# A change to a kernel

A Trainium2 kernel in raw Bass. Each change is traced through the code before it is run; then its result is given, and at the end why.

## The inputs

The reference program's inputs, by name, type and shape:

~~~text
x: float32 [32, 56, 128]
ctx_1024: float32 [32, 1500, 128]
L0_attn_w_qkv: float32 [128, 384]
L0_attn_proj_matrix: float32 [16, 8, 32]
L0_attn_w_out: float32 [128, 128]
L0_attn_b_out: float32 [128]
L0_xattn_Wq: float32 [128, 128]
L0_xattn_bq: float32 [128]
L0_xattn_Wk: float32 [128, 128]
L0_xattn_bk: float32 [128]
L0_xattn_Wv: float32 [128, 128]
L0_xattn_bv: float32 [128]
L0_xattn_Wo: float32 [128, 128]
L0_xattn_bo: float32 [128]
L0_ffn_W1: float32 [128, 512]
L0_ffn_b1: float32 [512]
L0_ffn_quantum_phases: float32 [512]
L0_ffn_quantum_weights_real: float32 [512]
L0_ffn_quantum_weights_imag: float32 [512]
L0_ffn_W2: float32 [512, 128]
L0_ffn_b2: float32 [128]
~~~

## The kernel

This version passes the check below. Parts that the changes do not touch are left out, as marked.

~~~python
from contextlib import ExitStack
import numpy as np
import concourse.bass as bass
from concourse import mybir
F32 = mybir.dt.float32
F16 = mybir.dt.float16
ALU = mybir.AluOpType
ACT = mybir.ActivationFunctionType
AX = mybir.AxisListType
P = 128
B, N, D = 32, 56, 128
S = 1500
H, HD = 16, 8
FEAT = 32
FF = 512
SLOT = 64
QUADS = B // 8
QT = 8 * SLOT
G = 4
GC = 4 * N
HQ = H * N
KP = 125
KT = S // KP
KC = 3
CH = S // KC
MB = HQ // P
NM = MB * KC
ROWS = 97
SHIFT = 64.0
PBUF = 4
RING = 3
KVW = 33
SCALE = float(HD) ** -0.5
EPS = 1e-5
ROUND = 1.5 * 2.0 ** 23
INV2PI = float(1.0 / (2.0 * np.pi))
TWO_PI_BELOW = 6.283185
C1 = 6.28125
C2 = 0.0019350051879882812
C3 = float(2.0 * np.pi - C1 - C2)
PACK = {}
_at = 0
for _name, _w in (("ident", P), ("wqT", P), ("wkT", P), ("wv", P), ("proj", H * FEAT), ("w_out", P),
                  ("WqT", P), ("bq", 1), ("maskKV", 32), ("rows", 3 * P),
                  ("WkT", P), ("WvT", P), ("WoT", P), ("WoSlots", 4 * P), ("selA", P),
                  ("selB", P), ("maskQ", 4), ("maskM", H), ("W1", FF), ("W2", FF),
                  ("bk", 1), ("bv", 1), ("b1", 4), ("theta", 4), ("wr", 4), ("wi", 4)):
    PACK[_name] = (_at, _w)
    _at += _w
PACKW = _at
PACK_FIRST = PACK["WkT"][0]
def wait_past(engine, semaphore, count):
    if not isinstance(count, int) or count > 0:
        engine.wait_ge(semaphore, count)
def settle(engine, counter):
    engine.nop().then_inc(counter, 1)
STORE_ORDER = (0, 1, 3, 2)
END_SLOT = 2
X2T_STEPS = (2, 4, 6)
FBUF = 4
PROJECT_LAG = 5
AHEAD = 2
ROOT_UNIT = 4
M_COUNTS = (2, 2, 3, 2, 3, 2, 3, 2, 2)
V_STEPS, T_STEPS, Y_STEP = (0, 2, 4), (8, 9, 10), 6
T1_AFTER = (10, 12, 14)
X_STEP = 11
TAIL = [("K", c) for c in range(KC)]
def unit_plan(u):
    steps = [[] for _ in range(KT)]
    m = 0
    for t, count in enumerate(M_COUNTS, start=1):
        for _ in range(count):
            steps[t].append(("M", m))
            m += 1
    for i, t in enumerate(V_STEPS):
        steps[t].append(("V", i))
    for i, t in enumerate(T_STEPS):
        steps[t].append(("T", i))
    steps[X_STEP].append(("X", 0))
    steps[0].insert(0, ("R", 0))
    if u == 0:
        steps[Y_STEP].insert(0, ("Y", 0))
    return steps
def ring_slots():
    rounds = [[unit for step in unit_plan(u) for unit in step] + TAIL for u in range(2)]
    first, second = len(rounds[0]), len(rounds[1])
    skip = -(first + second) % RING
    return [{unit: k % RING for k, unit in enumerate(rounds[0])},
            {unit: (first + k + (skip if unit in TAIL else 0)) % RING for k, unit in enumerate(rounds[1])}]
def early_bank(kind, i):
    if kind == "K1":
        return 4 + i
    order = [("T", c) for c in range(KC)] + [("K", c) for c in range(KC)] + [("V", c) for c in range(KC)]
    for j in range(NM):
        order += [("M", j)] + ([("T1", T1_AFTER.index(j))] if j in T1_AFTER else [])
    return 2 + (order + [("X", 0)]).index((kind, i)) % 4
def build(nc, ctx_dram, x_dram, pack_dram, out_dram):
    with ExitStack() as stack:
        pack = stack.enter_context(nc.sbuf_tensor("pack", [P, PACKW], F32))
        def w(name):
            at, width = PACK[name]
            return pack[:, at:at + width]
        row_at = PACK["rows"][0]
        shared = {
            "pack": pack, "w": w, "ident": w("ident"), "wslots": w("WoSlots").rearrange("p (s n) -> p s n", s=4),
# ... lines 107 to 110 left out
        for name, shape in (("eps", [P, 1]), ("b2_all", [P, P]), ("x_all", [P, QUADS, 4 * D]),
                            ("u_bias", [P, 4]), ("s_coef", [P, 4])):
            shared[name] = stack.enter_context(nc.sbuf_tensor(name, shape, F32))
        psum = stack.enter_context(nc.psum_tensor("psum", [P, 8, 512], F32))
        shared["psum"], shared["banks"] = psum, [psum[:, i, :] for i in range(8)]
        decoder_block(nc, ctx_dram, x_dram, pack_dram, out_dram, shared)
def ln_stats(dve, src, stats, mv, sems, q):
    stats_done, var_ready, settled = sems
    for p in range(4):
        last = dve.bn_stats(stats[:, p, :], src[:, p * D:(p + 1) * D])
    last.then_inc(stats_done, 1)
    dve.wait_ge(stats_done, q + 1)
    settle(dve, settled)
    for p in range(4):
        last = dve.bn_aggr(mv[:, p, :], stats[:, p, :])
    last.then_inc(var_ready, 1)
def ln_apply(dve, src, dst, mv, std, rstd, std_ready, rstd_ready, q):
    dve.wait_ge(std_ready, q + 1)
    dve.reciprocal(rstd[:, :], std[:, :]).then_inc(rstd_ready, 1)
    dve.wait_ge(rstd_ready, q + 1)
    for p in range(4):
        last = dve.tensor_scalar(dst[:, p * D:(p + 1) * D], src[:, p * D:(p + 1) * D],
                                 mv[:, p, 0:1], rstd[:, p:p + 1], ALU.subtract, ALU.mult)
    return last
def decoder_block(nc, ctx_dram, x_dram, pack_dram, out_dram, m):
    pack, w, ident, eps, b2_all, wslots = (m[k] for k in ("pack", "w", "ident", "eps", "b2_all", "wslots"))
    x_all, psum, banks, u_bias, s_coef = (m[k] for k in ("x_all", "psum", "banks", "u_bias", "s_coef"))
    x_pairs = x_all[:, :, :].rearrange("p q (a d) -> p (q a) d", a=4)
    TPB = 8
    slots = ring_slots()
    plans = [unit_plan(0), unit_plan(1)]
    with ExitStack() as stack:
        def sb(name, shape, dt=F32):
            return stack.enter_context(nc.sbuf_tensor(name, shape, dt))
        def sem(name):
            return stack.enter_context(nc.semaphore(name))
        wqp, wkp = sb("wqp", [P, H * FEAT]), sb("wkp", [P, H * FEAT])
        WkH, WkL = sb("WkH", [P, P], F16), sb("WkL", [P, P], F16)
        WvH, WvL = sb("WvH", [P, P], F16), sb("WvL", [P, P], F16)
        ones = sb("ones", [P, P])
        eps_z = sb("eps_z", [P, 1])
# ... lines 152 to 166 left out
        x1T = sb("x1T", [P, QT])
        qh = sb("qh", [P, B * SLOT], F16)
        ql = sb("ql", [P, B * SLOT], F16)
        q_stack = sb("q_stack", [96, G, B * SLOT], F16)
        stats, mv = sb("stats", [P, 4, 6]), sb("mv", [P, 4, 2])
        std, rstd = sb("std", [P, 4]), sb("rstd", [P, 4])
# ... lines 173 to 178 left out
        split_hi, split_done = sem("split_hi"), sem("split_done")
        c_step, turns_in, sin_done = sem("c_step"), sem("turns_in"), sem("sin_done")
        xq_ready, xres_ready, xT_ps, xT_sb = sem("xq_ready"), sem("xres_ready"), sem("xT_ps"), sem("xT_sb")
        feat_ps, feat_act, feat_done = sem("feat_ps"), sem("feat_act"), sem("feat_done")
        v_ps, v_sb, kv_ps, kv_sb = sem("v_ps"), sem("v_sb"), sem("kv_ps"), sem("kv_sb")
        at_ps, den_done, rden_done, aT_done = sem("at_ps"), sem("den_done"), sem("rden_done"), sem("aT_done")
        yo_ps, xr_done = sem("yo_ps"), sem("xr_done")
        ln1_stats, ln1_var, ln1_std, ln1_rstd = sem("ln1_stats"), sem("ln1_var"), sem("ln1_std"), sem("ln1_rstd")
        x1_done, x1_kept = sem("x1_done"), sem("x1_kept")
        x1T_ps, x1T_sb, q_ps, qh_done, ql_done = (sem("x1T_ps"), sem("x1T_sb"), sem("q_ps"), sem("qh_done"),
                                                  sem("ql_done"))
        q_stacked = sem("q_stacked")
        sp_settled, pool_settled, dve_settled = sem("sp_settled"), sem("pool_settled"), sem("dve_settled")
        mask_kv = w("maskKV").rearrange("p (e a c) -> p e a c", e=1, a=1).to_broadcast([P, 2, 8, 32])
        x_view = x_dram.rearrange("(a e) n d -> e n a d", e=2)
        c_in = sb("c_in", [P, 2, KT * D])
        c_hl = sb("c_hl", [P, 2 * KT, D], F16)
        cT = sb("cT", [P, 2 * KT, P], F16)
        kh, kl = sb("kh", [P, S], F16), sb("kl", [P, S], F16)
        k_stack = [sb(f"k_stack{i}", [P, G, S + 4], F16) for i in range(2)]
        q_diag = [sb(f"q_diag{i}", [P, HQ], F16) for i in range(2)]
        q_max = [sb(f"q_max{i}", [P, HQ], F16) for i in range(2)]
        v_ext = [sb(f"v_ext{i}", [P, KT, G, 48]) for i in range(2)]
        probs = sb("probs", [P, PBUF, HQ])
        mx = sb("mx", [P, NM])
        mrow = sb("mrow", [P, MB])
        m16, mT = sb("m16", [P, MB], F16), sb("mT", [MB, P], F16)
        ident16 = sb("ident16", [P, P], F16)
        o_sb = sb("o_sb", [P, 2, GC])
        r_sb = sb("r_sb", [P, 2, GC])
        o_n = sb("o_n", [P, 4, 2, SLOT])
        c_loaded, c_hi, c_split = [sem("c_loaded0"), sem("c_loaded1")], sem("c_hi"), sem("c_split")
        ready = {k: sem(f"unit_{k}") for k in "TKVMXRY"}
        cT_done, kh_done, kl_done, v_done, mx_done = (sem("cT_done"), sem("kh_done"), sem("kl_done"),
                                                      sem("v_done"), sem("mx_done"))
        m_fold, m_cast, m_ready, m_placed = sem("m_fold"), sem("m_cast"), sem("m_ready"), sem("m_placed")
        qd_ready, qm_ready, k_stacked = sem("qd_ready"), sem("qm_ready"), sem("k_stacked")
        s_ready, p_ready, pv_done = sem("s_ready"), sem("p_ready"), sem("pv_done")
        o_copied, r_inv, o_ready, y_added = sem("o_copied"), sem("r_inv"), sem("o_ready"), sem("y_added")
        init, o_zeroed = sem("init"), sem("o_zeroed")
        INIT = 2 + 6
        relu_buf = probs[:, :, :].rearrange("p b n -> p (b n)")[:, 0:4 * 512].rearrange("p (u n) -> p u n", u=4)
        x2T = kf
# ... lines 222 to 236 left out
        UNITS = QUADS * G
        LAST = QUADS - 1
        W1, W2 = w("W1"), w("W2").rearrange("p (g n) -> p g n", g=G)
        out_view = out_dram.rearrange("(q p e) n d -> q e n p d", q=QUADS, e=2)
        X2T_BANK, F_BANKS = banks[5], (banks[4], banks[7])
# ... lines 242 to 244 left out
        O = banks[7]
        PER = {"T": 3, "K": 3, "V": 3, "M": NM, "X": 1, "R": 1, "Y": 1}
        DONE = {"T": cT_done, "K": kl_done, "V": v_done, "M": mx_done, "X": m_ready, "R": r_inv, "Y": y_added}
        with nc.Block() as block:
            @block.sync
            def _(sp):
                sp.dma_start(pack[:, 0:PACK_FIRST], pack_dram[:, 0:PACK_FIRST]).then_inc(pack_first, 16)
                sp.wait_ge(x_zeroed, 1)
                for e in range(2):
                    sp.dma_start(x_pairs[SLOT * e:SLOT * e + N, 0:4, :], x_view[e, :, 0:4, :]
                                 ).then_inc(x_first, 16)
                sp.dma_start(pack[:, PACK_FIRST:], pack_dram[:, PACK_FIRST:]).then_inc(pack_rest, 16)
                for e in range(2):
                    sp.dma_start(x_pairs[SLOT * e:SLOT * e + N, 4:, :], x_view[e, :, 4:, :]
                                 ).then_inc(x_rest, 16)
                def load(n, buf):
                    src = ctx_dram[bass.ds(n, 1), :, :].rearrange("o (p t) d -> p (o t d)", t=KT)
                    sp.dma_start(c_in[0:KP, buf, :], src).then_inc(c_loaded[buf], 16)
                load(0, 0)
                load(1, 1)
                def stack_q(q):
                    sp.wait_ge(ql_done, q + 1)
                    settle(sp, sp_settled)
                    wait_past(sp, q_stacked, q * 192)
                    if not isinstance(q, int):
                        settle(sp, sp_settled)
                    for c, part in enumerate((qh, ql, qh)):
                        for g in range(G):
                            sp.dma_start(q_stack[32 * c:32 * c + 32, g, bass.ds(q * QT, QT)],
                                         part[32 * g:32 * g + 32, bass.ds(q * QT, QT)]).then_inc(q_stacked, 16)
                stack_q(0)
                with sp.Fori(1, QUADS - 1) as q:
                    stack_q(q)
                def stack_k(n, u):
                    sp.wait_ge(kl_done, (n + 1) * KC)
                    settle(sp, sp_settled)
                    for c, part in enumerate((kh, kh, kl)):
                        for g in range(G):
                            sp.dma_start(k_stack[u][32 * c:32 * c + 32, g, 0:S],
                                         part[32 * g:32 * g + 32, :]).then_inc(k_stacked, 16)
                def place_m(n, u):
                    sp.wait_ge(m_ready, n + 1)
                    settle(sp, sp_settled)
                    sp.dma_start(q_diag[u][96:97, :].rearrange("o (r c) -> o r c", c=P), mT[:, :]).then_inc(m_placed, 16)
# ... lines 289 to 295 left out
                def body(b, u, stage2, load4):
                    if load4:
                        sp.wait_ge(c_split, b + 3)
                        settle(sp, sp_settled)
                        load(b + 4, u)
                    if stage2:
                        wait_past(sp, s_ready, b * KT)
                        settle(sp, sp_settled)
                        stack_k(b + 1, 1 - u)
                        place_m(b + 1, 1 - u)
# ... lines 306 to 312 left out
                for count, q in enumerate(STORE_ORDER):
                    sp.wait_ge(out_ready, count + 1)
                    for e in range(2):
                        sp.dma_start(out_view[q, e, :, :, :],
                                     x_all[SLOT * e:SLOT * e + N, q, :].rearrange("r (p d) -> r p d", p=4)
                                     ).then_inc(stored, 16)
                sp.wait_ge(stored, QUADS * 32)
            @block.gpsimd
            def _(pool):
# ... lines 322 to 326 left out
                def x_quad(q):
                    return x_all[:, bass.ds(q, 1), :].rearrange("p o n -> p (o n)")
                def copy_x(q):
                    if isinstance(q, int) and q == 0:
                        pool.wait_ge(x_first, 32)
                    else:
                        pool.wait_ge(x_rest, 32)
                        pool.wait_ge(xT_ps, q)
                        settle(pool, pool_settled)
                    nc.gpsimd.tensor_copy(xq[:, :], x_quad(q)).then_inc(xq_ready, 1)
                def add_b_out(q):
                    if isinstance(q, int) and q == 0:
                        pool.wait_ge(row_done, 2)
                    else:
                        pool.wait_ge(xr_done, q)
                        settle(pool, pool_settled)
                    nc.gpsimd.tensor_tensor(
                        xres[:, :].rearrange("p (a d) -> p a d", a=4), x_quad(q).rearrange("p (a d) -> p a d", a=4),
                        b_all[:, :].rearrange("p (o d) -> p o d", o=1).to_broadcast([P, 4, D]),
                        ALU.add).then_inc(xres_ready, 1)
                def keep_x1(q):
                    pool.wait_ge(x1_done, q + 1)
                    pool.wait_ge(xres_ready, q + 1)
                    settle(pool, pool_settled)
                    nc.gpsimd.tensor_copy(x_all[:, bass.ds(q, 1), :].rearrange("p o n -> p (o n)"),
                                          x1[:, :]).then_inc(x1_kept, 1)
                def split(n, buf, half):
                    pool.wait_ge(c_loaded[buf], half * 16 + 16)
                    settle(pool, pool_settled)
                    src = c_in[0:KP, buf, :].rearrange("p (t d) -> p t d", t=KT)
                    nc.gpsimd.tensor_copy(c_hl[0:KP, 0:KT, :], src).then_inc(c_hi, 1)
                    pool.wait_ge(c_hi, n + 1)
                    nc.gpsimd.tensor_tensor(c_hl[0:KP, KT:2 * KT, :], src, c_hl[0:KP, 0:KT, :],
                                            ALU.subtract).then_inc(c_split, 1)
                def diag_q(n, u):
                    q = q_stack[0:96, :, bass.ds(n * SLOT, N)].rearrange("p g (o n) -> p g o n", o=1)
                    nc.gpsimd.tensor_tensor(
                        q_diag[u][0:96, :].rearrange("p (g h n) -> p g h n", g=G, h=4),
                        q.to_broadcast([96, G, 4, N]),
                        w("maskQ")[0:96, :].rearrange("p (o h e) -> p o h e", o=1, e=1).to_broadcast([96, G, 4, N]),
                        ALU.mult).then_inc(qd_ready, 1)
                def max_q(n, u):
                    q = qh[:, bass.ds(n * SLOT, N)].rearrange("p (o n) -> p o n", o=1)
                    nc.gpsimd.tensor_tensor(
                        q_max[u][:, :].rearrange("p (h n) -> p h n", h=H), q.to_broadcast([P, H, N]),
                        w("maskM").rearrange("p (h o) -> p h o", o=1).to_broadcast([P, H, N]),
                        ALU.mult).then_inc(qm_ready, 1)
                copy_x(0)
                add_b_out(0)
                pool.wait_ge(c_zeroed, 1)
                split(0, 0, 0)
                copy_x(1)
                with pool.Fori(1, QUADS - 1) as q:
                    copy_x(q + 1)
                    add_b_out(q)
                    keep_x1(q - 1)
                add_b_out(QUADS - 1)
                keep_x1(QUADS - 2)
                pool.wait_ge(init, INIT)
                pool.wait_ge(q_stacked, 192)
                pool.wait_ge(pack_rest, 16)
                max_q(0, 0)
                diag_q(0, 0)
                pool.wait_ge(ready["T"], 3)
                split(1, 1, 0)
                max_q(1, 1)
                keep_x1(QUADS - 1)
                pool.wait_ge(ready["T"], 6)
                split(2, 0, 1)
                pool.wait_ge(q_stacked, 192 * QUADS)
                def body(b, pair, u, s1, s2, s3):
                    if s2:
                        wait_past(pool, s_ready, b * KT)
                        settle(pool, pool_settled)
                        diag_q(b + 1, 1 - u)
                    if s1:
                        pool.wait_ge(ready["M"], (b + 1) * NM)
                        settle(pool, pool_settled)
                        max_q(b + 2, u)
                    if s3:
                        pool.wait_ge(ready["T"], b * 3 + 9)
                        split(b + 3, 1 - u, pair + 1 + u)
                for b in range(2):
                    body(b, 0, b, True, True, True)
# ... lines 411 to 415 left out
                def add_b2(q):
                    pool.wait_ge(x2T_ps, q + 1)
                    xs = x_all[:, q, :].rearrange("p (a d) -> p a d", a=4)
                    nc.gpsimd.tensor_tensor(xs, xs, b2_all[:, :].rearrange("p (o d) -> p o d", o=1
                                                                           ).to_broadcast([P, 4, D]),
                                            ALU.add).then_inc(x2b_done, 1)
                for q in range(LAST):
# ... lines 423 to 429 left out
            def _(act):
# ... lines 431 to 435 left out
                def x_T(q):
                    act.wait_ge(xT_ps, q + 1)
                    nc.scalar.copy(xT[:, :], banks[0]).then_inc(xT_sb, 1)
                def front(q, back, ahead):
                    act.wait_ge(v_ps, q + 1)
                    for e in range(2):
                        rows = slice(SLOT * e, SLOT * e + SLOT)
                        nc.scalar.copy(v_s[rows, :, e, 0:32], banks[0][rows, :].rearrange("p (a c) -> p a c", c=32)
                                       ).then_inc(v_sb, 1)
                    for u in range(8):
# ... lines 446 to 458 left out
                def denominators(q):
                    act.wait_ge(at_ps, q + 1)
                    nc.scalar.activation(den[:, :], banks[7], ACT.Identity, bias=eps_z[:, 0:1]).then_inc(den_done, 1)
                def root(q):
                    act.wait_ge(ln1_var, q + 1)
                    nc.scalar.activation(std[:, :], mv[:, :, 1], ACT.Sqrt, bias=eps[:, 0:1]).then_inc(ln1_std, 1)
                def x1_T(q):
                    act.wait_ge(x1T_ps, q + 1)
                    nc.scalar.copy(x1T[:, :], banks[1]).then_inc(x1T_sb, 1)
                def q_hi(q):
                    act.wait_ge(q_ps, q + 1)
                    nc.scalar.activation(qh[:, bass.ds(q * QT, QT)], banks[1], ACT.Identity,
                                         bias=w("bq")).then_inc(qh_done, 1)
                def exp(b, t):
                    act.wait_ge(s_ready, b * KT + t + 1)
                    wait_past(act, pv_done, b * KT + t - PBUF + 1)
                    nc.scalar.activation(probs[0:KP, t % PBUF, :].rearrange("p (a c) -> p a c", a=2),
                                         scores[t % 2][0:KP, :, 0:2 * GC], ACT.Exp, scale=SCALE).then_inc(p_ready, 1)
                def v_copy(n, i, u, bank):
                    act.wait_ge(ready["V"], n * 3 + i + 1)
                    nc.scalar.copy(v_ext[u][0:KP, 4 * i:4 * i + 4, :, 8:40],
                                   bank[0:KP, :].rearrange("p (t j c) -> p t j c", t=4, j=G)).then_inc(v_done, 1)
                def m_copy(n, bank):
                    act.wait_ge(ready["X"], n + 1)
                    wait_past(act, m_placed, n * 16)
                    nc.scalar.copy(mT[:, :], bank.bitcast(F16)[0:MB, 0:P]).then_inc(m_ready, 1)
                def k_hi(n, i, bank):
                    act.wait_ge(ready["K"], n * 3 + i + 1)
                    if i == 0:
                        wait_past(act, ready["M"], n * NM)
                        wait_past(act, k_stacked, n * 192)
                    nc.scalar.activation(kh[:, i * CH:(i + 1) * CH], bank[:, 0:CH], ACT.Identity,
                                         bias=w("bk")).then_inc(kh_done, 1)
# ... lines 492 to 508 left out
                for i in range(KC):
                    act.wait_ge(ready["T"], KC + i + 1)
                    nc.scalar.copy(cT[:, i * TPB:(i + 1) * TPB, :],
                                   banks[early_bank("T1", i)].bitcast(F16).rearrange("p (t k) -> p t k", t=TPB)
# ... lines 513 to 532 left out
                def root_f(k, lo, hi, count):
                    act.wait_ge(ln_var[k], count)
                    nc.scalar.activation(std_f[:, k, lo:hi], mv_f[:, k, lo:hi, 1], ACT.Sqrt,
                                         bias=eps[:, 0:1]).then_inc(ln_std[k], 1)
                def x2_T(q):
                    act.wait_ge(x2T_ps, q + 1)
                    nc.scalar.copy(x2T[:, q, :], X2T_BANK).then_inc(x2T_sb, 1)
# ... lines 540 to 547 left out
                def turn(k):
                    act.wait_ge(h_ps, k + 1)
                    nc.scalar.activation(turns[:, k % FBUF, :], banks[k % G], ACT.Identity,
                                         bias=u_bias[:, k % G:k % G + 1], scale=0.1 * INV2PI).then_inc(turns_ready, 1)
# ... lines 552 to 567 left out
            def _(pe):
                pe.wait_ge(pack_first, 16)
                for i, name in enumerate(("wqT", "wkT")):
                    nc.tensor.matmul(banks[2 + i], w(name), w("proj"), start=True, stop=True).then_inc(fold_ps, 1)
                pe.wait_ge(consts, 3)
                nc.tensor.matmul(banks[4][:, 0:P], ones[0:1, :], m["b_out_row"], start=True, stop=True)
# ... lines 574 to 577 left out
                def x_T(q):
                    pe.wait_ge(xq_ready, q + 1)
                    for p in range(4):
                        last = nc.tensor.transpose(banks[0][:, p * P:(p + 1) * P], xq[:, p * D:(p + 1) * D], ident)
                    last.then_inc(xT_ps, 1)
                def values(q):
                    pe.wait_ge(xT_sb, q + 1)
                    for p in range(4):
                        last = nc.tensor.matmul(banks[0][:, p * P:(p + 1) * P], xT[:, p * P:(p + 1) * P], w("wv"),
                                                start=True, stop=True)
                    last.then_inc(v_ps, 1)
                def features(q, u):
                    wait_past(pe, feat_act, q * 8 + u - 3)
                    if u < 4:
                        mm = nc.tensor.matmul(banks[2 + u], xT[:, u * P:(u + 1) * P], wkp[:, :], start=True, stop=True)
                    else:
                        mm = nc.tensor.matmul(banks[u - 2], wqp[:, (u - 4) * P:(u - 3) * P], xT[:, :], start=True,
                                              stop=True)
                    mm.then_inc(feat_ps, 1)
                def key_values(q, i):
# ... lines 598 to 603 left out
                    for p in (2 * i, 2 * i + 1):
                        for g in range(G):
                            last = nc.tensor.matmul(banks[6 + p % 2][:, 2 * KVW * g:2 * KVW * (g + 1)],
                                                    kf[:, p, g * P:(g + 1) * P],
                                                    v_s[:, p * G + g, :, :].rearrange("p e c -> p (e c)"),
                                                    start=True, stop=True)
                    last.then_inc(kv_ps, 1)
                def attend(q):
                    pe.wait_ge(feat_done, q * 8 + 8)
                    pe.wait_ge(kv_sb, q * 2 + 2)
                    for p in range(4):
                        for e in range(2):
                            tok = slice(p * P + SLOT * e, p * P + SLOT * e + SLOT)
                            for bank, sums in ((banks[6], kvn), (banks[7], kvd)):
                                for g in range(G):
                                    last = nc.tensor.matmul(bank[32 * g:32 * g + 32, tok],
                                                            sums[:, p // 2, p % 2, 2 * g + e, :], qf[:, g, tok],
                                                            start=True, stop=True)
                    last.then_inc(at_ps, 1)
                def out_projection(q):
                    pe.wait_ge(aT_done, q + 1)
                    for p in range(4):
                        last = nc.tensor.matmul(banks[1][:, p * P:(p + 1) * P], aT[:, p * P:(p + 1) * P], w("w_out"),
                                                start=True, stop=True)
                    last.then_inc(yo_ps, 1)
                def x1_T(q):
                    pe.wait_ge(x1_done, q + 1)
                    for p in range(4):
                        last = nc.tensor.transpose(banks[1][:, p * P:(p + 1) * P], x1[:, p * D:(p + 1) * D], ident)
                    last.then_inc(x1T_ps, 1)
                def queries(q):
                    pe.wait_ge(x1T_sb, q + 1)
                    nc.tensor.matmul(banks[1], w("WqT"), x1T[:, :], start=True, stop=True).then_inc(q_ps, 1)
                def front(q, back, ahead):
                    values(q)
# ... lines 639 to 659 left out
                def unit(kind, i, n, u, bank, before):
                    if before is not None:
                        held, j, k = before
                        pe.wait_ge(DONE[held], k * PER[held] + j + 1)
                    if kind == "T":
                        if i == 0:
                            pe.wait_ge(c_split, n + 1)
                        out = bank.bitcast(F16).rearrange("p (t k) -> p t k", t=TPB)
                        for j in range(TPB):
                            last = nc.tensor.transpose(out[:, j, :], c_hl[:, i * TPB + j, :], ident16[:, :])
                    elif kind == "K":
                        if i == 0:
                            pe.wait_ge(cT_done, n * 3 + 3)
                        for k, (wt, part) in enumerate(((WkH, 0), (WkH, KT), (WkL, 0))):
                            last = nc.tensor.matmul(bank[:, 0:CH], wt[:, :],
                                                    cT[:, part + 4 * i:part + 4 * i + 4, 0:KP],
                                                    start=(k == 0), stop=(k == 2))
                    elif kind == "V":
                        for j in range(4):
                            for k, (part, wt) in enumerate(((0, WvH), (KT, WvH), (0, WvL))):
                                last = nc.tensor.matmul(bank[:, j * P:(j + 1) * P], cT[:, part + 4 * i + j, :],
                                                        wt[:, :], start=(k == 0), stop=(k == 2))
                    elif kind == "M":
                        r, c = divmod(i, KC)
                        if i == 0:
                            pe.wait_ge(kh_done, n * KC + KC)
                            pe.wait_ge(qm_ready, n + 1)
                        last = nc.tensor.matmul(bank[:, 0:CH], q_max[u][:, r * P:(r + 1) * P],
                                                kh[:, c * CH:(c + 1) * CH], start=True, stop=True)
                    elif kind == "X":
                        pe.wait_ge(m_cast, n + 1)
                        last = nc.tensor.transpose(bank.bitcast(F16)[0:MB, 0:P], m16[:, :], ident16[:, :])
                    elif kind == "R":
                        pe.wait_ge(o_copied, n + 1)
                        nc.tensor.matmul(bank[:, 0:3 * N], w("selA"), o_sb[:, u, 0:3 * N], start=True, stop=True)
                        last = nc.tensor.matmul(bank[:, 3 * N:GC], w("selB"), o_sb[:, u, 3 * N:GC], start=True,
                                                stop=True)
                    else:
                        pe.wait_ge(o_ready, n * 2 + 2)
                        for s in range(4):
                            last = nc.tensor.matmul(bank[:, 0:D], o_n[:, s, :, :].rearrange("p e n -> p (e n)"),
                                                    wslots[:, s, :], start=(s == 0), stop=(s == 3))
                    last.then_inc(ready[kind], 1)
                def score(b, t, u):
                    if t == 0:
                        pe.wait_ge(k_stacked, (b + 1) * 16 * 12)
                        pe.wait_ge(qd_ready, b + 1)
                        pe.wait_ge(m_placed, (b + 1) * 16)
                    wait_past(pe, p_ready, b * KT + t - 1)
                    for g in range(G):
                        last = nc.tensor.matmul(scores[t % 2][:, g // 2, (g % 2) * GC:(g % 2 + 1) * GC],
                                                k_stack[u][0:ROWS, g, t * KP:t * KP + P],
                                                q_diag[u][0:ROWS, g * GC:(g + 1) * GC], start=True, stop=True)
                    last.then_inc(s_ready, 1)
                def pv(b, t, u):
# ... lines 715 to 718 left out
                    for j in range(G):
                        at = j * GC
                        nc.tensor.matmul(O[32 * j:32 * j + 32, 0:3 * N], v_ext[u][0:KP, t, j, 0:32],
                                         probs[0:KP, t % PBUF, at:at + 3 * N], start=(t == 0), stop=(t == KT - 1),
                                         skip_group_check=True)
                    for j in range(G):
                        at = j * GC
                        last = nc.tensor.matmul(O[32 * j:32 * j + 16, 3 * N:GC], v_ext[u][0:KP, t, j, 32:48],
                                                probs[0:KP, t % PBUF, at + 3 * N:at + GC], start=False,
                                                stop=(t == KT - 1), skip_group_check=True)
                    last.then_inc(pv_done, 1)
                def body(b, pair, u, s1, s2, before):
                    held = [("X", 0, b)] * RING
                    for c in range(KC):
                        if s2:
                            held[slots[1 - u]["K", c]] = ("K", c, b + 1)
                    def go(kind, i):
                        n = {"T": b + 2, "K": b + 2, "R": b - 1, "Y": pair - 1}.get(kind, b + 1)
                        if {"T": s1, "K": s1, "R": before, "Y": before}.get(kind, s2):
                            slot = slots[u][kind, i]
                            unit(kind, i, n, u if kind in "TK" else 1 - u, ring[slot], held[slot])
                            held[slot] = (kind, i, n)
                    lag = 1 if s2 else 3
                    for t in range(KT):
                        score(b, t, u)
                        if not s2 and t in X2T_STEPS:
                            x2_T(X2T_STEPS.index(t))
                        half = (len(plans[u][t]) + 1) // 2
                        for kind, i in plans[u][t][:half]:
                            go(kind, i)
                        if t >= lag:
                            pv(b, t - lag, u)
                        for kind, i in plans[u][t][half:]:
                            go(kind, i)
                    for c in range(KC):
                        go("K", c)
                        if c < lag:
                            pv(b, KT - lag + c, u)
                def x2_T(q):
                    pe.wait_ge(x2_done, q + 1)
                    wait_past(pe, x2T_sb, q)
                    for p in range(4):
                        last = nc.tensor.transpose(X2T_BANK[:, p * P:(p + 1) * P], x_all[:, q, p * D:(p + 1) * D],
                                                   ident)
                    last.then_inc(x2T_ps, 1)
                def hidden(k):
                    q, g = divmod(k, G)
                    if g == 0:
                        pe.wait_ge(x2T_sb, q + 1)
                    wait_past(pe, z_ready, k - G + 1)
                    nc.tensor.matmul(banks[g], W1[:, g * P:(g + 1) * P], x2T[:, q, :], start=True,
                                     stop=True).then_inc(h_ps, 1)
                def project(k):
                    q, g = divmod(k, G)
                    pe.wait_ge(hid_ready, k + 1)
                    if g == 0:
                        wait_past(pe, y_done, q - 1)
                    for p in range(4):
                        last = nc.tensor.matmul(F_BANKS[q % 2][:, p * P:(p + 1) * P],
                                                hid[q % 2][:, g, p * P:(p + 1) * P], W2[:, g, :],
                                                start=(g == 0 and p == 0), stop=(g == G - 1), skip_group_check=True)
                    if g == G - 1:
                        last.then_inc(f_ps, 1)
                def early(kind, n, units):
                    for i in units:
                        bank = early_bank(kind, i)
                        unit(kind[0], i, n, n, banks[bank], held[bank])
                        held[bank] = (kind[0], i, n)
# ... lines 787 to 790 left out
                pe.wait_ge(feat_act, QUADS * 8)
                early("T", 0, range(KC))
                nc.tensor.matmul(banks[0][0:1, 0:P], w("bv"), w("WoT"), start=True, stop=True).then_inc(row_ps, 1)
                x1_T(QUADS - 2)
                early("K", 0, [0])
                queries(QUADS - 2)
                early("K", 0, range(1, KC))
                early("V", 0, range(KC))
                early("M", 0, range(0, 4))
                attend(QUADS - 1)
# ... lines 801 to 810 left out
                early("X", 0, [0])
                early("K1", 1, range(KC))
                pe.wait_ge(ql_done, QUADS)
                pe.wait_ge(row_done, 3)
# ... lines 815 to 834 left out
            def _(dve):
                dve.memset(v_s[:, :, :, :], 0.0).then_inc(v_zeros, 1)
                dve.wait_ge(v_zeros, 1)
                for e in range(2):
                    dve.memset(v_s[SLOT * e:SLOT * e + N, :, e, 32:33], 1.0).then_inc(v_ones, 1)
                dve.memset(k_stack[0][96:97, :, :], SHIFT).then_inc(init, 1)
                dve.wait_ge(row_ps, 1)
# ... lines 842 to 845 left out
                def feature(q, u):
                    dve.wait_ge(feat_act, q * 8 + u + 1)
                    if u == 0:
                        wait_past(dve, kv_ps, q * 2)
                    if u == 4:
                        wait_past(dve, at_ps, q)
                    dst = kf[:, u, :] if u < 4 else qf[:, u - 4, :]
                    dve.scalar_tensor_tensor(dst, e_buf[:, u % 4, :], 1.0, relu_buf[:, u % 4, :], ALU.min,
                                             ALU.add).then_inc(feat_done, 1)
                def residual(q):
                    dve.wait_ge(yo_ps, q + 1)
                    dve.wait_ge(xres_ready, q + 1)
                    dve.tensor_tensor(xr[:, :], banks[1], xres[:, :], ALU.add).then_inc(xr_done, 1)
                    dve.wait_ge(xr_done, q + 1)
                    ln_stats(dve, xr, stats, mv, (ln1_stats, ln1_var, dve_settled), q)
                def normalise(q):
                    wait_past(dve, x1_kept, q)
                    ln_apply(dve, xr, x1, mv, std, rstd, ln1_std, ln1_rstd, q).then_inc(x1_done, 1)
                def key_values(q, i):
                    dve.wait_ge(kv_ps, q * 2 + i + 1)
                    if i == 0:
                        wait_past(dve, at_ps, q)
                    src = psum[:, 6:8, 0:8 * KVW].rearrange("p b (a c) -> p b a c", a=8)
                    dve.tensor_tensor(kvn[:, i, :, :, :], src[:, :, :, 0:32], mask_kv, ALU.mult)
                    dve.tensor_tensor(kvd[:, i, :, :, :], src[:, :, :, 32:33].to_broadcast([P, 2, 8, 32]), mask_kv,
                                      ALU.mult).then_inc(kv_sb, 1)
                def q_lo(q):
                    dve.wait_ge(qh_done, q + 1)
                    dve.scalar_tensor_tensor(ql[:, bass.ds(q * QT, QT)], banks[1], w("bq"),
                                             qh[:, bass.ds(q * QT, QT)], ALU.add, ALU.subtract).then_inc(ql_done, 1)
                def attend(q):
                    dve.wait_ge(den_done, q + 1)
                    dve.reciprocal(rden[:, :], den[:, :]).then_inc(rden_done, 1)
                    dve.wait_ge(rden_done, q + 1)
                    dve.tensor_tensor(aT[:, :], banks[6], rden[:, :], ALU.mult).then_inc(aT_done, 1)
# ... lines 881 to 908 left out
                def chain(ins):
                    ins.then_inc(c_step, 1)
                    steps[0] += 1
                    dve.wait_ge(c_step, steps[0])
# ... lines 913 to 920 left out
                chain(dve.scalar_tensor_tensor(u_bias[:, :], w("b1"), 0.1 * INV2PI, f0, ALU.mult, ALU.add))
                chain(dve.tensor_scalar(f0, f0, 0.5, -0.5, ALU.min, ALU.max))
                chain(dve.tensor_scalar(f1, f0, 0.25, None, ALU.add))
                chain(dve.tensor_scalar(n, f1, ROUND, -ROUND, ALU.add, ALU.add))
                dve.tensor_tensor(f1, f1, n, ALU.subtract).then_inc(turns_in, 1)
                front(1, True)
                with dve.Fori(2, QUADS - 1) as q:
                    front(q, True)
                front(QUADS - 1, True, True)
                def t_copy(n, i, bank):
                    dve.wait_ge(ready["T"], n * 3 + i + 1)
                    if i == 0:
                        wait_past(dve, ready["V"], n * 3)
                        wait_past(dve, ready["K"], n * 3)
                    dve.tensor_copy(cT[:, i * TPB:(i + 1) * TPB, :],
                                    bank.bitcast(F16).rearrange("p (t k) -> p t k", t=TPB)).then_inc(cT_done, 1)
                def k_lo(n, i, bank):
                    dve.wait_ge(kh_done, n * 3 + i + 1)
                    if i == 0:
                        wait_past(dve, k_stacked, n * 192)
                    dve.scalar_tensor_tensor(kl[:, i * CH:(i + 1) * CH], bank[:, 0:CH], w("bk"),
                                             kh[:, i * CH:(i + 1) * CH], ALU.add, ALU.subtract).then_inc(kl_done, 1)
                def m_max(n, i, bank):
                    dve.wait_ge(ready["M"], n * NM + i + 1)
                    if i == 0:
                        wait_past(dve, m_fold, n)
                    dve.tensor_reduce(mx[:, i:i + 1], bank[:, 0:CH], AX.X, ALU.max).then_inc(mx_done, 1)
                def m_row(n):
                    dve.wait_ge(mx_done, (n + 1) * NM)
                    dve.tensor_reduce(mrow[:, :], mx[:, :].rearrange("p (r c) -> p r c", c=KC), AX.X,
                                      ALU.max).then_inc(m_fold, 1)
                    dve.wait_ge(m_fold, n + 1)
                    wait_past(dve, ready["X"], n)
                    dve.tensor_scalar(m16[:, 0:MB], mrow[:, :], -1.0 / SHIFT, None, ALU.mult).then_inc(m_cast, 1)
                def invert(b, u, bank):
                    dve.wait_ge(ready["R"], b + 1)
                    dve.reciprocal(r_sb[:, u, :], bank[:, 0:GC]).then_inc(r_inv, 1)
                def scale_o(b, u):
                    dve.wait_ge(r_inv, b + 1)
                    dve.tensor_tensor(o_n[:, :, u, 0:N], o_sb[:, u, :].rearrange("p (s n) -> p s n", s=4),
                                      r_sb[:, u, :].rearrange("p (s n) -> p s n", s=4), ALU.mult).then_inc(o_ready, 1)
                def add_y(pair, bank):
                    dve.wait_ge(ready["Y"], pair + 1)
                    xs = x_pairs[:, bass.ds(pair, 1), :].rearrange("p o d -> p (o d)")
                    dve.tensor_tensor(xs, bank[:, 0:D], xs, ALU.add).then_inc(y_added, 1)
                def o_copy(b, u):
                    dve.wait_ge(pv_done, b * KT + KT)
                    dve.tensor_copy(o_sb[:, u, :], O[:, 0:GC]).then_inc(o_copied, 1)
                for i in range(KC):
                    t_copy(0, i, banks[early_bank("T", i)])
                normalise(QUADS - 2)
                k_lo(0, 0, banks[early_bank("K", 0)])
                q_lo(QUADS - 2)
                for i in range(1, KC):
                    k_lo(0, i, banks[early_bank("K", i)])
                dve.wait_ge(row_ps, 2)
# ... lines 977 to 987 left out
                q_lo(QUADS - 1)
                for i in range(KC):
                    k_lo(1, i, banks[early_bank("K1", i)])
                dve.wait_ge(sin_done, 1)
# ... lines 992 to 995 left out
                def stats_of(k, pairs):
                    for a in pairs:
                        last = dve.bn_stats(stats_f[:, a, :], x_pairs[:, a, :])
                    last.then_inc(ln_stats_done[k], 1)
                def variances(k, pairs, count):
                    dve.wait_ge(ln_stats_done[k], count)
                    for a in pairs:
                        last = dve.bn_aggr(mv_f[:, k, a, :], stats_f[:, a, :])
                    last.then_inc(ln_var[k], 1)
                def invert_std(k, pairs, count):
                    dve.wait_ge(ln_std[k], count)
                    dve.reciprocal(rstd_f[:, k, pairs[0]:pairs[-1] + 1], std_f[:, k, pairs[0]:pairs[-1] + 1]
                                   ).then_inc(ln_rstd[k], 1)
                    dve.wait_ge(ln_rstd[k], count)
                def normalised(k, q):
                    for a in range(4 * q, 4 * q + 4):
                        last = dve.tensor_scalar(x_pairs[:, a, :], x_pairs[:, a, :], mv_f[:, k, a, 0:1],
                                                 rstd_f[:, k, a:a + 1], ALU.subtract, ALU.mult)
                    return last
                early = range(4 * LAST)
                def body(b, pair, u, s1, s2, before):
                    for t in range(KT):
                        for kind, i in plans[u][t]:
                            if kind in "MTRY":
                                bank = ring[slots[u][kind, i]]
# ... lines 1021 to 1033 left out
                            if kind == "Y" and before:
                                add_y(pair - 1, bank)
                    for i in range(KC):
                        if s1:
                            k_lo(b + 2, i, ring[slots[u]["K", i]])
# ... lines 1039 to 1050 left out
                def rounded(k):
                    dve.wait_ge(turns_ready, k + 1)
                    wait_past(dve, frac_ready, k - FBUF + 1)
                    dve.tensor_scalar(whole[:, k % FBUF, :], turns[:, k % FBUF, :], ROUND, -ROUND, ALU.add,
                                      ALU.add).then_inc(whole_ready, 1)
                def modulated(k):
                    dve.wait_ge(sine_ready, k + 1)
                    dve.scalar_tensor_tensor(z[:, k % FBUF, :], sine[:, k % FBUF, :], s_coef[:, k % G:k % G + 1],
                                             banks[k % G], ALU.mult, ALU.add).then_inc(z_ready, 1)
                def relu(k):
                    dve.wait_ge(z_ready, k + 1)
                    if k % G == 0:
                        wait_past(dve, f_ps, k // G - 1)
                    dve.tensor_scalar(hid[k // G % 2][:, k % G, :], z[:, k % FBUF, :], w("b1")[:, k % G:k % G + 1], 0.0,
                                      ALU.add, ALU.max).then_inc(hid_ready, 1)
                def sum3(q):
                    dve.wait_ge(f_ps, q + 1)
                    dve.wait_ge(x2b_done, q + 1)
                    dve.tensor_tensor(x_all[:, q, :], F_BANKS[q % 2], x_all[:, q, :], ALU.add).then_inc(y_done, 1)
                    dve.wait_ge(y_done, q + 1)
                    pairs = range(4 * q, 4 * q + 4)
                    stats_of(1, pairs)
                    variances(1, pairs, q + 1)
# ... lines 1074 to 1101 left out
def pack_inputs(i):
    t = {name: np.zeros((P, width), np.float32) for name, (_, width) in PACK.items()}
    f = {k: np.asarray(v) for k, v in i.items()}
    part = np.arange(P)
    t["ident"][part, part] = 1
    wqkv = f["L0_attn_w_qkv"]
    t["wqT"][:], t["wkT"][:], t["wv"][:] = wqkv[:, 0:D].T, wqkv[:, D:2 * D].T, wqkv[:, 2 * D:]
    for h in range(H):
        t["proj"][h * HD:(h + 1) * HD, h * FEAT:(h + 1) * FEAT] = f["L0_attn_proj_matrix"][h]
    t["w_out"][:] = f["L0_attn_w_out"]
    for name in ("Wq", "Wk", "Wv", "Wo"):
        t[name + "T"][:] = f["L0_xattn_" + name].T
    for h in range(H):
        j, s = divmod(h, 4)
        at = 32 * j + (8 + 8 * s if s < 3 else 0)
        t["WoSlots"][at:at + HD, s * P:(s + 1) * P] = f["L0_xattn_Wo"].T[h * HD:(h + 1) * HD]
    t["selA"][32 * (part // 32), part] = 1
    t["selB"][32 * (part // 32) + 8, part] = 1
    for h in range(4):
        t["maskKV"][32 * h:32 * h + 32, 8 * h:8 * h + 8] = 1
    for h in range(4):
        t["maskQ"][part % 32 // HD == h, h] = 1
    for h in range(H):
        t["maskM"][part // HD == h, h] = 1
    t["W1"][:] = f["L0_ffn_W1"]
    t["W2"][:] = f["L0_ffn_W2"].reshape(4, P, D).transpose(1, 0, 2).reshape(P, 4 * D)
    for name, key in (("bq", "L0_xattn_bq"), ("bk", "L0_xattn_bk"), ("bv", "L0_xattn_bv")):
        t[name][:, 0] = f[key]
    for name, key in (("b1", "L0_ffn_b1"), ("theta", "L0_ffn_quantum_phases"),
                      ("wr", "L0_ffn_quantum_weights_real"), ("wi", "L0_ffn_quantum_weights_imag")):
        t[name][:] = f[key].reshape(4, P).T
    for n, key in enumerate(("L0_attn_b_out", "L0_xattn_bo", "L0_ffn_b2")):
        t["rows"][0, n * P:(n + 1) * P] = f[key]
    return np.ascontiguousarray(np.concatenate([t[name] for name in PACK], axis=1))
def kernel(**inputs):
    import concourse.bacc as bacc
    from concourse.bass_utils import run_bass_kernel_spmd
    nc = bacc.Bacc("TRN2", target_bir_lowering=False, num_devices=1)
    arrays = {"ctx_in": np.ascontiguousarray(inputs["ctx_1024"]), "x_in": np.ascontiguousarray(inputs["x"]),
              "pack_in": pack_inputs(inputs)}
    drams = [nc.dram_tensor(name, a.shape, F32, kind="ExternalInput").ap() for name, a in arrays.items()]
    out = nc.dram_tensor("out", (B, N, D), F32, kind="ExternalOutput").ap()
    build(nc, *drams, out)
    return run_bass_kernel_spmd(nc, [arrays], core_ids=[0]).results[0]["out"]
~~~

## The check

Each version is built for the chip and then run in the instruction-level simulator with its race detector on. The run must end, and the outputs must be finite and agree with the reference within bounds. A version can fail by a data race, a semaphore race, a deadlock, NaN or inf, wrong values, a read of memory that it has not written, or a refusal by the build. The simulator fills memory that was never written with NaN and refuses most reads of bytes that still belong to an earlier tile.

## Change 1, to the kernel above

~~~diff
--- before.py
+++ after.py
@@ -43,7 +43,7 @@
 for _name, _w in (("ident", P), ("wqT", P), ("wkT", P), ("wv", P), ("proj", H * FEAT), ("w_out", P),
                   ("WqT", P), ("bq", 1), ("maskKV", 32), ("rows", 3 * P),
                   ("WkT", P), ("WvT", P), ("WoT", P), ("WoSlots", 4 * P), ("selA", P),
-                  ("selB", P), ("maskQ", 4), ("maskM", H), ("W1", FF), ("W2", FF),
+                  ("selB", P), ("maskQ", 4), ("maskM", 8), ("W1", FF), ("W2", FF),
                   ("bk", 1), ("bv", 1), ("b1", 4), ("theta", 4), ("wr", 4), ("wi", 4)):
     PACK[_name] = (_at, _w)
     _at += _w
@@ -61,7 +61,9 @@
 PROJECT_LAG = 5
 AHEAD = 2
 ROOT_UNIT = 4
-M_COUNTS = (2, 2, 3, 2, 3, 2, 3, 2, 2)
+M_COUNTS = (2, 2, 3, 2, 2, 3, 2, 2, 3)
+M_ORDER = [(r, c) for c in range(KC) for r in (0, 4, 1, 5, 2, 6, 3)]
+HALF = MB // 2
 V_STEPS, T_STEPS, Y_STEP = (0, 2, 4), (8, 9, 10), 6
 T1_AFTER = (10, 12, 14)
 X_STEP = 11
@@ -197,7 +199,7 @@
         kh, kl = sb("kh", [P, S], F16), sb("kl", [P, S], F16)
         k_stack = [sb(f"k_stack{i}", [P, G, S + 4], F16) for i in range(2)]
         q_diag = [sb(f"q_diag{i}", [P, HQ], F16) for i in range(2)]
-        q_max = [sb(f"q_max{i}", [P, HQ], F16) for i in range(2)]
+        q_max = [sb(f"q_max{i}", [P, HQ // 2], F16) for i in range(2)]
         v_ext = [sb(f"v_ext{i}", [P, KT, G, 48]) for i in range(2)]
         probs = sb("probs", [P, PBUF, HQ])
         mx = sb("mx", [P, NM])
@@ -368,8 +370,8 @@
                 def max_q(n, u):
                     q = qh[:, bass.ds(n * SLOT, N)].rearrange("p (o n) -> p o n", o=1)
                     nc.gpsimd.tensor_tensor(
-                        q_max[u][:, :].rearrange("p (h n) -> p h n", h=H), q.to_broadcast([P, H, N]),
-                        w("maskM").rearrange("p (h o) -> p h o", o=1).to_broadcast([P, H, N]),
+                        q_max[u][:, :].rearrange("p (h n) -> p h n", h=H // 2), q.to_broadcast([P, H // 2, N]),
+                        w("maskM").rearrange("p (h o) -> p h o", o=1).to_broadcast([P, H // 2, N]),
                         ALU.mult).then_inc(qm_ready, 1)
                 copy_x(0)
                 add_b_out(0)
@@ -680,12 +682,24 @@
                                 last = nc.tensor.matmul(bank[:, j * P:(j + 1) * P], cT[:, part + 4 * i + j, :],
                                                         wt[:, :], start=(k == 0), stop=(k == 2))
                     elif kind == "M":
-                        r, c = divmod(i, KC)
+                        r, c = M_ORDER[i]
                         if i == 0:
                             pe.wait_ge(kh_done, n * KC + KC)
                             pe.wait_ge(qm_ready, n + 1)
-                        last = nc.tensor.matmul(bank[:, 0:CH], q_max[u][:, r * P:(r + 1) * P],
-                                                kh[:, c * CH:(c + 1) * CH], start=True, stop=True)
+                        keys = slice(c * CH, (c + 1) * CH)
+                        low, high, rest = slice(0, SLOT), slice(SLOT, P), HALF * P
+                        if r < HALF:
+                            last = nc.tensor.matmul(bank[:, 0:CH], q_max[u][low, r * P:(r + 1) * P], kh[low, keys],
+                                                    start=True, stop=True)
+                        elif r > HALF:
+                            at = P - SLOT + (r - HALF - 1) * P
+                            last = nc.tensor.matmul(bank[:, 0:CH], q_max[u][high, at:at + P], kh[high, keys],
+                                                    start=True, stop=True)
+                        else:
+                            nc.tensor.matmul(bank[low, 0:CH], q_max[u][low, rest:rest + SLOT], kh[low, keys],
+                                             start=True, stop=True)
+                            last = nc.tensor.matmul(bank[high, 0:CH], q_max[u][high, 0:SLOT], kh[high, keys],
+                                                    start=True, stop=True)
                     elif kind == "X":
                         pe.wait_ge(m_cast, n + 1)
                         last = nc.tensor.transpose(bank.bitcast(F16)[0:MB, 0:P], m16[:, :], ident16[:, :])
@@ -743,7 +757,8 @@
                         score(b, t, u)
                         if not s2 and t in X2T_STEPS:
                             x2_T(X2T_STEPS.index(t))
-                        half = (len(plans[u][t]) + 1) // 2
+                        pair = [kind for kind, i in plans[u][t][:2]] == ["M", "M"]
+                        half = 2 if pair else (len(plans[u][t]) + 1) // 2
                         for kind, i in plans[u][t][:half]:
                             go(kind, i)
                         if t >= lag:
@@ -944,7 +959,9 @@
                     dve.wait_ge(ready["M"], n * NM + i + 1)
                     if i == 0:
                         wait_past(dve, m_fold, n)
-                    dve.tensor_reduce(mx[:, i:i + 1], bank[:, 0:CH], AX.X, ALU.max).then_inc(mx_done, 1)
+                    r, c = M_ORDER[i]
+                    dve.tensor_reduce(mx[:, r * KC + c:r * KC + c + 1], bank[:, 0:CH], AX.X,
+                                      ALU.max).then_inc(mx_done, 1)
                 def m_row(n):
                     dve.wait_ge(mx_done, (n + 1) * NM)
                     dve.tensor_reduce(mrow[:, :], mx[:, :].rearrange("p (r c) -> p r c", c=KC), AX.X,
@@ -1121,8 +1138,8 @@
         t["maskKV"][32 * h:32 * h + 32, 8 * h:8 * h + 8] = 1
     for h in range(4):
         t["maskQ"][part % 32 // HD == h, h] = 1
-    for h in range(H):
-        t["maskM"][part // HD == h, h] = 1
+    for h in range(H // 2):
+        t["maskM"][part % SLOT // HD == h, h] = 1
     t["W1"][:] = f["L0_ffn_W1"]
     t["W2"][:] = f["L0_ffn_W2"].reshape(4, P, D).transpose(1, 0, 2).reshape(P, 4 * D)
     for name, key in (("bq", "L0_xattn_bq"), ("bk", "L0_xattn_bk"), ("bv", "L0_xattn_bv")):
~~~

### Trace

1. The diff, hunk by hunk.
   - `PACK`: `maskM` shrinks from 16 to 8 columns.
   - Constants: new `M_COUNTS`, plus `M_ORDER` and `HALF`.
   - `q_max`: 896 columns become 448.
   - `max_q` (GpSimd): eight head slots instead of sixteen.
   - `unit`, kind `"M"` (PE): 64-row contractions on partitions 0-63 or 64-127, with two matmuls for the middle block.
   - `body` (PE): a new local `pair`, and a new rule for `half`.
   - `m_max` (DVE): the `mx` column is now `r * KC + c`.
   - `pack_inputs`: the `maskM` rows are `part % SLOT // HD`.

2. Is the folded mask the same algebra? Partition p belongs to head p // 8. For p < 64, `part % 64 // 8` gives heads 0-7; for p >= 64 it gives heads 8-15 as columns 0-7. So the low half of `q_max` holds old columns 0-447 and the high half holds old columns 448-895. The broadcast shapes are [128, 8, 56], which is 448 = HQ // 2. `PACK_FIRST` is the offset of `WkT`, ahead of `maskM`, so the DMA split does not move. Packing and `w` both go by `PACK`, and the `t["maskM"]` width of 8 matches the loop over `H // 2`.

3. Are the blocks the right columns? HALF = 3.
   - r = 0, 1, 2 takes low columns 0, 128, 256 onward.
   - r = 4, 5, 6 takes `at` = 64, 192, 320 in the high half, which is old column 448 + at = 512, 640, 768, that is r * 128. The last slice ends at 448, the buffer's edge.
   - r = 3 takes low columns 384-447 onto bank rows 0-63 and high columns 0-63 (old 448-511) onto rows 64-127.
   All three cases reproduce the old rows.

4. Is the middle block safe in PSUM? Its two matmuls use different row halves of the array and one bank. The Trainium skill's PSUM page quotes AWS that different row tiles must not access one bank at once, while its measured collision is for one bank × quadrant. Here the outputs lie in quadrants 0-1 and 2-3, so the measured case is not met, though AWS's wider sentence leaves some doubt for silicon. Each `start=True` clears only the quadrants it writes. The increment sits on the second matmul, and the TensorE page says matmuls complete in program order.

5. Does `M_ORDER` cover everything? It has 3 × 7 = 21 entries, equal to NM, with all (r, c) pairs distinct. DVE writes column r * 3 + c, and `m_row` reads `"p (r c) -> p r c"` after `mx_done` reaches `(n + 1) * NM`. The columns are all written before they are read. `M_COUNTS` sums to 2+2+3+2+2+3+2+2+3 = 21 over steps 1-9, so the unit numbers are all issued, and the ring is derived from the same plan.

6. Now the hunk in `body`: `pair = [kind for kind, i in plans[u][t][:2]] == ["M", "M"]`. The signature is `def body(b, pair, u, s1, s2, before)`. Is the parameter still needed? The nested `go` has `n = {"T": b + 2, ..., "Y": pair - 1}.get(kind, b + 1)`. It is a closure over the same local, evaluated at each call. After the first pass through the loop body, `pair` is a bool rather than the pair number.

7. Run u = 0 by hand, where Y is planned. Slots by position k, mod 3:
   - step 0: R 0, V0 1
   - step 1: M0 2, M1 3
   - step 2: M2 4, M3 5, V1 6
   - step 3: M4-M6 at 7-9
   - step 4: M7 10, M8 11, V2 12
   - step 5: M9 13, M10 14
   - step 6: Y 15, M11 16, M12 17, M13 18
   At t = 6 the first two kinds are `["Y", "M"]`, so `pair` is False and `half` is (4 + 1) // 2 = 2. When `go("Y", 0)` runs with `before` true, n = False - 1 = -1, whatever pair is being processed. Python accepts this without an error.

8. First consequence: `unit` waits `pe.wait_ge(o_ready, n * 2 + 2)`, which is 0. It should be 2 * pair; for pair 1 it was 2. PE is thus no longer held by this line until `scale_o` has written `o_n`. Could something else hold it? PE's waits on later `mx_done` counts may come after `scale_o` on DVE's queue, but the position of `scale_o` in DVE's body is left out, so this alone is not settled.

9. Second consequence: `held[slot] = (kind, i, n)` stores ("Y", 0, -1) for slot 0. The next unit in slot 0 is M13 at position 18. Its guard is `pe.wait_ge(DONE[held], k * PER[held] + j + 1)`, which is `y_added >= -1 + 0 + 1 = 0`. That passes at once, where for pair 1 it was 1.

10. Does another wait order M13 after `add_y`? The two units between are M11 in slot 1, waiting for M9's `mx_done`, and M12 in slot 2, waiting for M10's `mx_done`. Both precede Y in DVE's plan order, so neither shows `add_y` done. M13 has i = 13, so the `i == 0` waits do not apply. The `pv` call between M11 and M12 has some lines left out; its visible operands are `v_ext`, `probs` and `O`, none of which is the Y bank. `score` at t = 6 precedes Y altogether.

11. The two accesses are then: DVE's `dve.tensor_tensor(xs, bank[:, 0:D], xs, ALU.add)`, reading columns 0-127 of the slot-0 bank after `ready["Y"]`, and PE's M13 matmuls, writing columns 0-499 of that bank on partitions 0-127. The PE write has no wait for the read. Program order on PE does not help, since the reader is DVE. The PSUM page calls a TensorE write with a VectorE access in one bank × quadrant a collision. M13 is also the two-part r = 3 block (`M_ORDER[13]` is (3, 1)), so all four quadrants are hit.

12. Is Y reached? The call sites are left out, but `before` gates both PE's Y and DVE's `add_y(pair - 1, bank)`, and the DVE body's `pair` is untouched. The attention output reaches `x_pairs` through Y, so some calls of the body must have it enabled.

13. Does the wait of 0 make a hang or a refusal? A wait for at least 0 is satisfied from the start; whether the builder objects to a constant 0 is not shown. No count is raised beyond what is produced, so a deadlock is not suggested. Wrong sums could follow where M13 overwrites Y early, but the unordered pair exists whichever side arrives first.

14. Weighing: the folded mask, the row blocks and the `mx` layout hold together. The rebinding of `pair` removes the ring-slot guard after Y and weakens the `o_ready` wait. The bank overwrite by M13 against `add_y`'s read is unordered on every schedule and should be met first, as a data race. Wrong values rank behind it, and a refusal of the zero wait behind that.

Verdict before the run: it fails with a data race (chance of passing: 4 in 100).

### Result

The version failed with a data race.

~~~text
PsumBankConflict: PSUM bank conflict (core 0): DVE READ(psum) and the earlier PE WRITE(psum) both use PSUM bank 4, partitions 0-31, and nothing orders them: the earlier instruction is PE instruction #1163 and engine DVE is only synchronized with PE instructions through #1152.
Prior Instruction I-2842 :  PE Matmult wait:S[y_added]>=0 out=[dt.float32@psum_set+2048:[[4096, 64], [1, 500]]] in=[dt.float16@kh_set+500:[[1500, 64], [1, 500]], dt.float16@q_max1_set+384:[[448, 64], [1, 64]]] start_tensor_calc=True stop_tensor_calc=True tile_size=(64, 64) tile_position=(0, 0) 
Current Instruction I-4544 : DVE TensorTensor out=[dt.float32@x_all_set:R[DVE_tmp_4551][[2048, 128], [1, 128]]] in=[dt.float32@psum_set+2048:[[4096, 128], [1, 128]], dt.float32@x_all_set:R[DVE_tmp_4551][[2048, 128], [1, 128]]] op=AluOpType.add  update:S[y_added]++1
~~~

## Trying a fix

Steps 6 to 11 found this fault. In the message, PE #1163 (I-2842) is the low half of M13, with the guard wait:S[y_added]>=0, and DVE I-4544 is `add_y` reading bank 4; DVE is synchronized only through #1152. The local needs a name other than `pair`.

~~~diff
--- before.py
+++ after.py
@@ -758,6 +758,6 @@
                         if not s2 and t in X2T_STEPS:
                             x2_T(X2T_STEPS.index(t))
-                        pair = [kind for kind, i in plans[u][t][:2]] == ["M", "M"]
-                        half = 2 if pair else (len(plans[u][t]) + 1) // 2
+                        two_m = [kind for kind, i in plans[u][t][:2]] == ["M", "M"]
+                        half = 2 if two_m else (len(plans[u][t]) + 1) // 2
                         for kind, i in plans[u][t][:half]:
                             go(kind, i)
~~~

With the parameter `pair` left alone, `go` passes `pair - 1` for Y again, so `o_ready` is awaited at 2 * pair and M13's guard asks for `y_added` >= pair. Unit order, counts and buffer sizes stay the same. The remaining risk is a second fault hidden by the first: the two row halves of r = 3 writing one bank, or the moved `pv` calls against the ring waits. Both looked consistent in the trace. Chance of passing: 88 in 100.

The patched version passed the check.

The run confirms that the new name removes the unordered pair under this check; the patched version was not run on a chip. The patch cures the fault, adds no order beyond the original and gives up no part of the change. The forecast's "Both looked consistent in the trace" is false: step 4 left a doubt for silicon, and no step weighed the moved `pv` calls against the ring waits.

## Why change 1 failed

`go` reads `pair` when it is called, so a rebinding in `body` changes every count formed from it. In the first kernel nothing rebound the name, and the same guard held the next write to Y's ring slot until `add_y` had read the bank.

The checker's rule is in the message: two engines on the same partitions of one bank with nothing ordering them.

On a chip. A run on a chip can go wrong too (not tried): the PSUM page says that a TensorE write overlapping a VectorE read of one bank × quadrant raises `PSUM_COLLISION`, and an early M13 overwrites Y's sums.

The trace in hindsight. The trace's forecast was right. Steps 6 to 11 decided it, and they hold. Step 1 is wrong where it calls `pair` a new local: the name is already a parameter, as step 6 finds.

The result settles step 13's doubt, since a wait for 0 was built and run. The weakness in step 8, the `o_ready` wait falling to 0, is not named by the message and depends on the left-out position of `scale_o`; the patched version lacks it, because `pair` keeps its number. Step 10 rested partly on left-out `pv` lines, and step 12 on left-out call sites. Step 4's doubt about row tiles in one bank on silicon stays open.

To carry over. When a change adds a local name to a function with a nested closure, check whether the name is already a parameter or a local that the closure or later code reads. Then recompute every wait count formed from it, since a count that is too low weakens the guard, and a count of 0 removes it, without an error from Python or the build.
